# State-space mixer, attention over a context, and mixture-of-experts block

A Trainium2 kernel in raw Bass, and a series of changes to it. Each change is traced through the code, then its result is given.

The kernel runs three stages, `mixer`, `attention` and `experts`, over a residual held in `acc`. Across the stages the sync engine issues the DMAs, the tensor engine multiplies and transposes into PSUM, the scalar and vector engines evacuate and combine, and GpSimd does memsets, low parts and powers. In `mixer`, weight chunks pass through `w_raw` into `w_hi` and `w_lo`, and the steps of four groups by four token blocks run in hardware loops. In `attention`, several batch rows are in flight: `for_max` and `row_max` find the score maxima of a later row, `turn_max` and `negate_max` prepare them, `store_max` writes them into `q_rows`, and `shifted`, `exponential` and `times_values` then form the softmax. Within a stage, ordering between engines comes from counted semaphores, raised by `then_inc` or `sem_inc` and awaited with `wait_ge` or `pe_wait`.

## The inputs

The reference program's inputs, by name, type and shape:

~~~text
x: float32 [16, 128, 256]
ctx_512: float32 [16, 128, 64]
L0_attn_W_in: float32 [9248, 256]
L0_attn_conv_w: float32 [512, 1, 4]
L0_attn_conv_b: float32 [512]
L0_attn_A_log: float32 [32]
L0_attn_D_param: float32 [512]
L0_attn_dt_bias: float32 [32]
L0_attn_W_out: float32 [256, 512]
L0_ffn_gate: float32 [8, 256]
L0_ffn_expert_bias: float32 [8]
L0_ffn_w1: float32 [8, 128, 256]
L0_ffn_w2: float32 [8, 256, 128]
L0_ffn_w3: float32 [8, 128, 256]
L0_ffn_shared_w1: float32 [128, 256]
L0_ffn_shared_w2: float32 [256, 128]
L0_ffn_shared_w3: float32 [128, 256]
~~~

## The kernel

This version passes the check below. Parts that the changes do not touch are left out, as marked.

~~~python
from contextlib import ExitStack
import concourse.bass as bass
from concourse import mybir
ALU = mybir.AluOpType
ACT = mybir.ActivationFunctionType
AX = mybir.AxisListType
F32 = mybir.dt.float32
F32R = mybir.dt.float32r
F16 = mybir.dt.float16
BF16 = mybir.dt.bfloat16
P = 128
BATCH, L, DM, DCTX = 16, 128, 256, 64
KT = DM // P
H, HD, NST = 32, 16, 128
DI = H * HD
GROUPS = DI // P
SLOTS = H // GROUPS
TB = 4
TOK = BATCH // TB * L
NB = BATCH // TB
STEPS = GROUPS * TB
CHUNKS = 1 + SLOTS
NEVER = -1e30
EXPERTS = 8
EPS = 1e-5
PAIRS = 14
def makers(nc, ctx):
    names = {}
    def sb(name, shape, dt):
        return ctx.enter_context(nc.sbuf_tensor(name, shape, dt))
    def ps(name, shape, dt=F32):
        return ctx.enter_context(nc.psum_tensor(name, shape, dt))
    def sem(name):
        if name not in names:
            names[name] = ctx.enter_context(nc.semaphore(name))
        return names[name]
# ... lines 37 to 48 left out
def mixer(nc, io, acc, moments):
    with ExitStack() as ctx:
        sb, ps, sem = makers(nc, ctx)
        xt_hi = sb("xt_hi", [P, KT, TB, TOK], F32R)
        xt_lo = sb("xt_lo", [P, KT, TB, TOK], F32R)
        w_raw = sb("w_raw", [P, CHUNKS, KT, 2 * P], F32)
        w_hi = sb("w_hi", [P, CHUNKS, KT, 2 * P], F32R)
        w_lo = sb("w_lo", [P, CHUNKS, KT, 2 * P], F32R)
        wdt = sb("wdt", [P, KT, H], F32)
        wo = sb("wo", [P, GROUPS, DM], F32)
        cw = sb("cw", [P, GROUPS, 5], F32)
        dskip = sb("dskip", [P, GROUPS], F32)
        dtb = sb("dtb", [P, 2], F32)
        ident = sb("ident", [P, P], F32)
        ones = sb("ones", [P, TOK], F32)
        spare = sb("spare_mx", [P, 4], F32)
# ... lines 65 to 73 left out
        th_gate = sb("th_gate", [P, TOK], F32)
        th_val = sb("th_val", [P, TOK], F32)
        gate2 = sb("gate2", [P, 2, TOK], F32)
        val_t = sb("val_t", [P, TOK], F32)
        val_pad = sb("val_pad", [P, 2, NB, 4, 2 * HD], F32)
        skip = sb("skip", [P, TOK], F32)
        yg = sb("yg", [P, TOK], F32)
        dz = sb("dz", [P, 6, TOK], F32)
        dpos = sb("dpos", [P, 3, TOK], BF16)
        stats = sb("stats0", [P, NB, 6], F32)
        block_mv = sb("block_mv0", [P, NB, 2], F32)
        pring = [ps(f"pring{i}", [P, TOK]) for i in range(3)]
        pscore = [ps(f"pscore{i}", [P, TOK]) for i in range(2)]
        pdecay = [ps(f"pdecay{i}", [P, 4, L]) for i in range(2)]
        py = ps("py", [P, TOK])
        order = ["val", "gate", "B0", "C0", "B1", "C1", "B2", "C2", "O0", "O1", "B3", "C3", "T"]
# ... lines 90 to 92 left out
        def consumed(eng, name, n):
            i = order.index(name) - 3
            m = n if i >= 0 else n - 1
            was = order[i % len(order)]
            if was == "val":
                eng.wait_ge(sem("conv_step"), 4 * m + 4)
            elif was == "gate":
                eng.wait_ge(sem("gate_silu"), m + 2)
            elif was[0] == "B":
                eng.wait_ge(sem("b_evac"), 8 * m + int(was[1]) + 2)
            elif was[0] == "C":
                eng.wait_ge(sem("c_evac"), 8 * m + int(was[1]) + 3)
            elif was[0] == "O":
                eng.wait_ge(sem("acc_add"), 2 * m + int(was[1]) + 1)
            else:
                eng.wait_ge(sem("val_pad"), m + 2)
        mean_var, rstd, expo = moments
        cum_d = nc.dram_tensor("cum_scratch", (3, TB, H, TOK), BF16, kind="Internal").ap()
        def grp_prev(n):
            return ((n + STEPS - 1) // TB) % GROUPS
        def tb_prev(n):
            return (n + STEPS - 1) % TB
        block = ctx.enter_context(nc.Block())
        @block.sync
        def _(sp):
            sp.dma_start(wdt[:], io["wdt"]).then_inc(sem("in_wdt"), 16)
            for t in range(TB):
                sp.dma_start(xt_raw[:, :, t, :], io["xt"][:, :, t, :]).then_inc(sem(f"in_xt{t}"), 16)
            sp.dma_start(dtb[:], io["dtb"]).then_inc(sem("in_dtb"), 16)
            def load_chunk(c):
                sp.dma_start(w_raw[:, c], io["w_in"][0, :, c]).then_inc(sem(f"in_w{c}"), 16)
            load_chunk(0)
            for t, name in ((cw, "cw"), (pair, "pair"), (ident, "ident")):
                sp.dma_start(t[:], io[name]).then_inc(sem("in_early"), 16)
            load_chunk(1)
            load_chunk(2)
            for par in range(2):
                sp.dma_start(em[:, par].rearrange("p q b n -> p (q b n)"), io["em_const"]).then_inc(sem("decay_const"), 16)
                sp.dma_start(ew[:, par], io["ew_const"]).then_inc(sem("decay_const"), 16)
            load_chunk(3)
            load_chunk(4)
            for c in range(5, CHUNKS):
                load_chunk(c)
            sp.wait_ge(sem("piece"), 3)
            for p in range(3):
                sp.dma_start(cum_d[p].rearrange("t h n -> (t h) n"), dpos[:, p, :]).then_inc(sem("cum_out"), 16)
            sp.wait_ge(sem("cum_out"), 48)
            sp.wait_ge(sem("decay_const"), 64)
            def load_pieces(tb, quad, par):
                src = cum_d[:, bass.ds(tb, 1), bass.ds(4 * quad, 4), :]
                sp.dma_start(ew[0:12, par, :],
                             src.rearrange("p t q n -> (p t) q n")).then_inc(sem(f"pieces{par}"), 16)
                sp.dma_start(em[32:35, par].rearrange("p q b n -> p q (b n)"),
                             src.rearrange("p t q n -> (p t) q n")).then_inc(sem(f"pieces{par}"), 16)
            for par in range(2):
                load_pieces(0, par, par)
            for t, name in ((dskip, "dskip"), (wo, "wo"), (expo, "expo")):
                sp.dma_start(t[:], io[name]).then_inc(sem("in_late"), 16)
            sp.dma_start(acc[:], io["x"]).then_inc(sem("in_x"), 16)
            def next_pieces(n):
                tb, grp = n % TB, n // TB
                for par in range(2):
                    sp.wait_ge(sem("decay_mm"), 8 * n + 4 * par - 4)
                    load_pieces(tb, grp * 2 + par, par)
            with sp.Fori(0, GROUPS - 1) as g:
                for c in range(CHUNKS):
                    sp.wait_ge(sem("w_ready"), CHUNKS * g + c + 1)
                    sp.dma_start(w_raw[:, c].rearrange("p k n -> p (k n)"),
                                 io["w_in"][bass.ds(g + 1, 1), :, c].rearrange("g p k n -> (g p) (k n)")).then_inc(sem(f"in_w{c}"), 16)
                with sp.Fori(1, TB + 1) as t:
                    next_pieces(g * TB + t)
            with sp.Fori(STEPS - TB + 1, STEPS) as n:
                next_pieces(n)
        @block.gpsimd
        def _(pool):
            def lo_part(g, c):
                pool.wait_ge(sem("w_hi"), CHUNKS * g + c + 1)
                nc.gpsimd.tensor_tensor(w_lo[:, c], w_raw[:, c], w_hi[:, c].bitcast(F32), ALU.subtract).then_inc(sem("w_ready"), 1)
            nc.gpsimd.memset(ones[:], 1.0).then_inc(sem("ones"), 1)
            for t in (bt[:, 1], ct[:, 1], val_pad[:], val_t[:], gate2[:], decay[:, 1]):
                nc.gpsimd.memset(t, 0.0).then_inc(sem("zeroed"), 1)
            nc.gpsimd.memset(spare[:, 0:1], 0.0).then_inc(sem("b_evac"), 1)
            nc.gpsimd.memset(spare[:, 1:2], 0.0).then_inc(sem("c_evac"), 2)
            nc.gpsimd.memset(spare[:, 2:3], 0.0).then_inc(sem("mixed"), 4)
            nc.gpsimd.memset(spare[:, 3:4], 0.0).then_inc(sem("val_pad"), 1)
            for c in range(CHUNKS):
                lo_part(0, c)
            with pool.Fori(1, GROUPS) as g:
                for c in range(CHUNKS):
                    lo_part(g, c)
            pool.wait_ge(sem("in_late"), 48)
            for t in range(TB - 1):
                pool.wait_ge(sem("ln_var"), t + 1)
                r = rstd[:, t * NB:t * NB + NB]
                nc.gpsimd.tensor_tensor(r, r, expo[:, 0:NB], ALU.pow).then_inc(sem("ln_rstd"), 1)
        @block.scalar
        def _(act):
            for t in range(TB):
                act.wait_ge(sem(f"in_xt{t}"), 16)
                nc.scalar.copy(xt_hi[:, :, t, :], xt_raw[:, :, t, :]).then_inc(sem("xt_hi"), 1)
            def hi_part(g, c, first=False):
                act.wait_ge(sem(f"in_w{c}"), 16 * g + 16)
                if not first:
                    if c == 0:
                        act.wait_ge(sem("gate_proj"), TB * g)
                    else:
                        act.wait_ge(sem("c_proj"), (TB * g - 1) * SLOTS + c)
                nc.scalar.copy(w_hi[:, c], w_raw[:, c]).then_inc(sem("w_hi"), 1)
            hi_part(0, 0, True)
            hi_part(0, 1, True)
            act.wait_ge(sem("in_dtb"), 16)
            nc.scalar.activation(dz[:, 5, 0:1], dtb[:, 1:2], ACT.Exp).then_inc(sem("rate"), 1)
            act.wait_ge(sem("dt_abs"), 1)
            nc.scalar.activation(dz[:, 2, :], dz[:, 1, :], ACT.Exp, scale=-1.0).then_inc(sem("dt_log"), 1)
            act.wait_ge(sem("dt_log"), 1)
            nc.scalar.activation(dz[:, 3, :], dz[:, 2, :], ACT.Ln, bias=1.0).then_inc(sem("dt_log"), 1)
            for c in range(2, CHUNKS):
                hi_part(0, c, True)
            nc.scalar.activation(dz[:, 5, 1:2], dz[:, 5, 0:1], ACT.Exp).then_inc(sem("decay_exp"), 2)
            def decays(n, e):
                par = e // 4
                act.wait_ge(sem("decay_mm"), 8 * n + e + 1)
                if e % 4 == 0:
                    act.wait_ge(sem("mixed"), 8 * n + 4 * par + 1)
                nc.scalar.activation(decay[:, par, :, e % 4, :], pdecay[e % 2][:], ACT.Exp).then_inc(sem("decay_exp"), 1)
            def evac_b(n, s):
                act.wait_ge(sem("b_proj"), 8 * n + s + 1)
                act.wait_ge(sem("score_mm"), 8 * n + s + 1)
                nc.scalar.copy(bt[:, s % 2, 0], bank[f"B{s}"][:]).then_inc(sem("b_hi"), 1)
            def evac_c(n, s):
                act.wait_ge(sem("c_proj"), 8 * n + s + 1)
                nc.scalar.copy(ct[:, s % 2, 0], bank[f"C{s}"][:]).then_inc(sem("c_hi"), 1)
            def step(n, refill=None):
                decays(n, 0)
                decays(n, 1)
                act.wait_ge(sem("gate_proj"), n + 1)
                act.wait_ge(sem("gate_silu"), n + 1)
                nc.scalar.activation(th_gate[:], bank["gate"][:], ACT.Tanh, scale=0.5).then_inc(sem("gate_tanh"), 1)
                act.wait_ge(sem("conv_step"), 4 * n + 4)
                act.wait_ge(sem("val_silu"), n + 1)
                nc.scalar.activation(th_val[:], conv_h[:].rearrange("p b n -> p (b n)"), ACT.Tanh).then_inc(sem("val_tanh"), 1)
                if refill is not None:
                    hi_part(refill, 0)
                evac_b(n, 0)
                decays(n, 2)
                evac_c(n, 0)
                decays(n, 3)
                evac_b(n, 1)
                if refill is not None:
                    hi_part(refill, 1)
                evac_c(n, 1)
                decays(n, 4)
                evac_b(n, 2)
                evac_c(n, 2)
                decays(n, 5)
                evac_b(n, 3)
                decays(n, 6)
                evac_c(n, 3)
                if refill is not None:
                    hi_part(refill, 2)
                    hi_part(refill, 3)
                decays(n, 7)
                for s in range(4, SLOTS):
                    evac_b(n, s)
                    if refill is not None:
                        hi_part(refill, s)
                    evac_c(n, s)
                if refill is not None:
                    hi_part(refill, SLOTS)
            with act.Fori(0, GROUPS - 1) as g:
                with act.Fori(0, TB - 1) as t:
                    step(g * TB + t)
                step(g * TB + TB - 1, g + 1)
            with act.Fori(STEPS - TB, STEPS) as n:
                step(n)
        @block.vector
        def _(dve):
            dve.sem_inc(sem("gate_silu"), 1)
            dve.sem_inc(sem("val_silu"), 1)
            for t in range(TB):
                dve.wait_ge(sem("xt_hi"), t + 1)
                nc.vector.tensor_tensor(xt_lo[:, :, t, :], xt_raw[:, :, t, :], xt_hi[:, :, t, :].bitcast(F32), ALU.subtract).then_inc(sem("xt_lo"), 1)
            dve.wait_ge(sem("dt_mm"), 1)
            dve.wait_ge(sem("in_dtb"), 16)
            nc.vector.tensor_scalar(dz[:, 0, :], pscore[0][:], dtb[:, 0:1], None, ALU.add).then_inc(sem("dt_z"), 1)
            dve.wait_ge(sem("dt_z"), 1)
            nc.vector.scalar_tensor_tensor(out=dz[:, 1, :], in0=dz[:, 0, :], scalar=-1.0, in1=dz[:, 0, :],
# ... lines 280 to 307 left out
            def weigh(n, s):
                m = 8 * n + s + 1
                par = (s // 4) % 2
                dve.wait_ge(sem("score_mm"), m + 2)
                if s in (0, 4):
                    dve.wait_ge(sem("decay_exp"), 8 * n + 5 + 4 * par + 1)
                    dve.wait_ge(sem("y_mm"), 2 * n + par + 1)
                nc.vector.tensor_tensor(mt[:, par, s % 4], pscore[(s + 1) % 2][:],
                                        decay[:, par, s % 4].rearrange("p b n -> p (b n)"), ALU.mult).then_inc(sem("mixed"), 1)
            def skip_and_gate(n):
                dve.wait_ge(sem("in_late"), 48)
                dve.wait_ge(sem("y_mm"), 2 * n + 2)
                nc.vector.scalar_tensor_tensor(out=skip[:], in0=val_t[:], scalar=dskip[:, bass.ds(grp_prev(n), 1)], in1=py[:],
                                               op0=ALU.mult, op1=ALU.add).then_inc(sem("skip_add"), 1)
                dve.wait_ge(sem("skip_add"), n + 1)
                dve.wait_ge(sem("out_mm"), 2 * n + 1)
                nc.vector.scalar_tensor_tensor(out=yg[:], in0=skip[:], scalar=0.5, in1=gate2[:, bass.ds((n + 1) % 2, 1), :].rearrange("p o n -> p (o n)"),
                                               op0=ALU.mult, op1=ALU.mult).then_inc(sem("gated"), 1)
            def add_out(n, half):
                b0 = tb_prev(n) * NB + 2 * half
                a = acc[:, bass.ds(b0, 2), :]
                dve.wait_ge(sem("in_x"), 16)
                dve.wait_ge(sem("out_mm"), 2 * n + half + 2)
                nc.vector.tensor_tensor(a, bank[f"O{half}"][:].rearrange("p (b m) -> p b m", b=2), a, ALU.add).then_inc(sem("acc_add"), 1)
            def low_b(n, s):
                dve.wait_ge(sem("b_hi"), 8 * n + s + 1)
                nc.vector.tensor_tensor(bt[:, s % 2, 1], bank[f"B{s}"][:], bt[:, s % 2, 0], ALU.subtract).then_inc(sem("b_evac"), 1)
            def low_c(n, s):
                dve.wait_ge(sem("c_hi"), 8 * n + s + 1)
                nc.vector.tensor_tensor(ct[:, s % 2, 1], bank[f"C{s}"][:], ct[:, s % 2, 0], ALU.subtract).then_inc(sem("c_evac"), 1)
            def norm_block(n, part):
                if part == 0:
                    dve.wait_ge(sem("acc_add"), 2 * n + 2)
                norm_part(nc, dve, sem, acc, stats, block_mv, mean_var, rstd, n - (STEPS - TB + 1), part)
            def step(n, norm=False):
                g = n // TB
                v = bank["val"][:].rearrange("p (b n) -> p b n", b=NB)
                dve.wait_ge(sem("val_proj"), n + 1)
                nc.vector.tensor_scalar(conv_h[:], v, cw[:, bass.ds(g, 1), 3], cw[:, bass.ds(g, 1), 4], ALU.mult, ALU.add).then_inc(sem("conv_step"), 1)
                weigh(n, -1)
                for k in range(1, 4):
                    dve.wait_ge(sem("conv_step"), 4 * n + k)
                    nc.vector.scalar_tensor_tensor(out=conv_h[:, :, k:], in0=v[:, :, :L - k], scalar=cw[:, bass.ds(g, 1), 3 - k],
                                                   in1=conv_h[:, :, k:], op0=ALU.mult, op1=ALU.add).then_inc(sem("conv_step"), 1)
                dve.wait_ge(sem("gate_tanh"), n + 1)
                nc.vector.scalar_tensor_tensor(out=gate2[:, bass.ds(n % 2, 1), :].rearrange("p o n -> p (o n)"), in0=th_gate[:], scalar=1.0, in1=bank["gate"][:],
                                               op0=ALU.add, op1=ALU.mult).then_inc(sem("gate_silu"), 1)
                skip_and_gate(n)
                low_b(n, 0)
                dve.wait_ge(sem("val_tanh"), n + 1)
                nc.vector.scalar_tensor_tensor(out=val_t[:], in0=th_val[:], scalar=1.0, in1=conv_h[:].rearrange("p b n -> p (b n)"),
                                               op0=ALU.add, op1=ALU.mult).then_inc(sem("val_silu"), 1)
                low_c(n, 0)
                low_b(n, 1)
                low_c(n, 1)
                weigh(n, 0)
                low_b(n, 2)
                low_c(n, 2)
                weigh(n, 1)
                add_out(n, 0)
                add_out(n, 1)
                low_b(n, 3)
                low_c(n, 3)
                weigh(n, 2)
                dve.wait_ge(sem("val_turned"), n + 1)
                t = bank["T"][:].rearrange("p (b q r d) -> p b q r d", b=NB, q=4, r=2)
                for par in range(2):
                    c = nc.vector.tensor_copy(val_pad[:, par, :, :, par * HD:par * HD + HD], t[:, :, :, par, :])
                c.then_inc(sem("val_pad"), 1)
                for s in range(4, SLOTS):
                    low_b(n, s)
                    low_c(n, s)
                    weigh(n, s - 1)
                    if norm:
                        norm_block(n, s - 4)
            with dve.Fori(0, STEPS - TB + 1) as n:
                step(n)
            with dve.Fori(STEPS - TB + 1, STEPS) as n:
                step(n, norm=True)
            weigh(STEPS, -1)
            skip_and_gate(STEPS)
            add_out(STEPS, 0)
            add_out(STEPS, 1)
        @block.tensor
        def _(pe):
            pe.sem_inc(sem("score_mm"), 1)
            pe.sem_inc(sem("y_mm"), 1)
            pe.sem_inc(sem("out_mm"), 1)
            pe.wait_ge(sem("in_wdt"), 16)
            for t in range(TB):
                pe.wait_ge(sem(f"in_xt{t}"), 16)
                for k in range(KT):
                    mm = nc.tensor.matmul(pscore[0][32 * t:32 * t + H, :], wdt[:, k, :], xt_raw[:, k, t, :],
                                          start=(k == 0), stop=(k == KT - 1), skip_group_check=True)
            mm.then_inc(sem("dt_mm"), 1)
            pe.wait_ge(sem("zeroed"), 7)
            pe.wait_ge(sem("xt_lo"), TB)
# ... lines 405 to 425 left out
            def decay_sums(n, e):
# ... lines 427 to 431 left out
                nc.tensor.matmul(pdecay[e % 2][:, :, 0:2 * PAIRS], pair[:, 0:P], pair[:, P:].rearrange("p (q n) -> p q n", q=4),
                                 start=False, stop=True, skip_group_check=True).then_inc(sem("decay_mm"), 1)
            def outputs(n, par):
                pe.wait_ge(sem("mixed"), 8 * n + 4 * par + 9)
# ... lines 436 to 438 left out
                for b in range(NB):
                    for q in range(4):
                        cols = slice(b * L, b * L + L)
                        mm = nc.tensor.matmul(py[32 * q:32 * q + 32, cols], val_pad[:, par, b, q, :], mt[:, par, q, cols],
                                              start=(par == 0 and b == 0), stop=(par == 1), skip_group_check=True)
                mm.then_inc(sem("y_mm"), 1)
            def out_project(n, last=False):
                pe.wait_ge(sem("in_late"), 48)
                pe.wait_ge(sem("gated"), n + 1)
                for half in range(2):
                    if not last:
                        consumed(pe, f"O{half}", n)
                    for b in range(2):
                        c = (2 * half + b) * L
                        mm = nc.tensor.matmul(bank[f"O{half}"][:, b * DM:b * DM + DM], yg[:, c:c + L],
                                              wo[:, bass.ds(grp_prev(n), 1), :].rearrange("p o m -> p (o m)"), start=True, stop=True)
                    mm.then_inc(sem("out_mm"), 1)
            def turn_values(n):
                consumed(pe, "T", n)
                pe.wait_ge(sem("val_silu"), n + 2)
                for b in range(NB):
                    mm = nc.tensor.transpose(bank["T"][:, b * L:b * L + L], val_t[:, b * L:b * L + L], ident[:])
                mm.then_inc(sem("val_turned"), 1)
            with pe.Fori(0, STEPS) as n:
                project(n, "val", 0, 0, "val_proj")
# ... lines 464 to 491 left out
def attention(nc, io, acc, moments, small, w_up, w_gate, w_down):
    with ExitStack() as ctx:
# ... lines 494 to 517 left out
        block = ctx.enter_context(nc.Block())
        @block.sync
        def _(sp):
            sp.dma_start(ctx_t[:], io["ctx_t"]).then_inc(sem("in_ctx"), 16)
            sp.dma_start(ident[:], io["ident"]).then_inc(sem("in_ident"), 16)
            sp.dma_start(ident16[:], io["ident16"]).then_inc(sem("in_ident"), 16)
            sp.wait_ge(sem("k_zero"), TB)
            for kv in range(4):
                sp.dma_start(k_rows[96 + 8 * kv:97 + 8 * kv, :, :, kv, :], io["ones16"]).then_inc(sem("k_load"), 16)
            for j, part in enumerate((0, 0, 1)):
                sp.wait_ge(sem("ctx_lo" if part else "ctx_hi"), 2 if part else 1)
                for kv in range(4):
                    r = 32 * j + 8 * kv
                    sp.dma_start(k_rows[r:r + 8, :, :, kv, :].rearrange("d b t n -> d (b t) n"), ctx_parts[8 * kv:8 * kv + 8, part]).then_inc(sem("k_load"), 16)
            def load_values(b, slot):
                sp.dma_start(vals[:, slot], io["vals"][bass.ds(b, 1)].rearrange("b p h d -> p (b h) d")).then_inc(sem(f"vals{slot}"), 16)
            def store_max(b, slot):
                sp.wait_ge(sem("neg_max"), b + 1)
                sp.dma_start(q_rows[96::8, bass.ds(b, 1)].rearrange("p o t g n -> p (o t g n)"), neg_mx[:, slot]).then_inc(sem(f"max_row{slot}"), 16)
            load_values(0, 0)
            load_values(1, 1)
            store_max(0, 0)
            store_max(1, 1)
            for i, w in enumerate(("w_up", "w_gate", "w_down")):
                sp.dma_start(w_raw[:, i], io[w]).then_inc(sem(f"in_{w}"), 16)
            for name in ("router", "ebias", "earlier", "s_up", "s_down"):
                sp.dma_start(small[name][:], io[name]).then_inc(sem("in_small"), 16)
            def supply(b, slot):
                store_max(b, slot)
                sp.wait_ge(sem("av_mm"), 2 * b)
                load_values(b, slot)
            with sp.Fori(1, BATCH // 2) as i:
                for slot in range(2):
                    supply(2 * i + slot, slot)
        @block.gpsimd
        def _(pool):
            for t in range(TB):
                nc.gpsimd.memset(k_rows[:, t * NB:t * NB + NB].rearrange("p b t k n -> p (b t k n)").bitcast(F32), 0.0).then_inc(sem("k_zero"), 1)
                if t == 0:
                    nc.gpsimd.memset(q_parts[:, :, :, 3, :].rearrange("p b i c -> p (b i) c"), 0.0).then_inc(sem("q_zero"), 1)
            pool.wait_ge(sem("last_var"), 1)
            r = rstd[:, BATCH - NB:]
            nc.gpsimd.tensor_tensor(r, r, expo[:, 0:NB], ALU.pow).then_inc(sem("last_rstd"), 1)
            pool.wait_ge(sem("ctx_hi"), 1)
            nc.gpsimd.tensor_tensor(ctx_parts[:, 1, BATCH:], ctx_t[:, BATCH:], ctx_parts[:, 0, BATCH:], ALU.subtract).then_inc(sem("ctx_lo"), 1)
            for i, (name, w) in enumerate((("w_up", w_up), ("w_gate", w_gate), ("w_down", w_down))):
                pool.wait_ge(sem(f"in_{name}"), 16)
                nc.gpsimd.tensor_copy(w[:], w_raw[:, i]).then_inc(sem("w_bf16"), 1)
            pool.wait_ge(sem("w_bf16"), 3)
            pool.wait_ge(sem("in_small"), 16 * 5)
            for t in range(TB - 1):
                pool.wait_ge(sem("ln_var"), t + 1)
                r = rstd[:, t * NB:t * NB + NB]
                nc.gpsimd.tensor_tensor(r, r, expo[:, 0:NB], ALU.pow).then_inc(sem("ln_rstd"), 1)
        @block.scalar
        def _(act):
            def evac_turned(b):
                act.wait_ge(sem("q_turn_mm"), b + 1)
                nc.scalar.copy(q_rows[:, b].rearrange("p t g n -> p (t g) n"), turned[b % 4]).then_inc(sem("q_rows_even"), 1)
            for b in range(BATCH):
                if b >= BATCH - NB:
                    act.wait_ge(sem("last_x"), b - (BATCH - NB) + 1)
                if b >= SLOTS:
                    act.wait_ge(sem("q_turn_mm"), b - SLOTS + 1)
                nc.scalar.copy(q_parts[:, b % SLOTS, :, 0:3:2, :],
                               acc[:, b].rearrange("p (i c) -> p i c", c=32).unsqueeze(2).broadcast_to([P, 8, 2, 32])).then_inc(sem("q_hi"), 1)
                if b % 2 == 0 and b >= 2:
                    evac_turned(b - 2)
            evac_turned(BATCH - 2)
            act.wait_ge(sem("in_ident"), 32)
            nc.scalar.activation(spare[0:1, 0:1], ident16[0:1, 0:1], ACT.Exp).then_inc(sem("probs"), 4)
            nc.scalar.copy(spare[0:1, 1:2], ident16[0:1, 0:1]).then_inc(sem("out_evac"), 1)
            def negate_max(b, slot):
                act.wait_ge(sem("mx_turn"), b + 1)
                nc.scalar.mul(neg_mx[:, slot], pmx_t, -1.0).then_inc(sem("neg_max"), 1)
            def exponential(b, i):
                act.wait_ge(sem("tr_mm"), 8 * b + i + 1)
                act.wait_ge(sem("av_mm"), 2 * b + i // 4 + 1)
                nc.scalar.activation(probs[:, i], ptr[i % 4][:], ACT.Exp, scale=float(8.0 ** -0.5)).then_inc(sem("probs"), 1)
            def evac_out(b, t):
                act.wait_ge(sem("av_mm"), 2 * b + t + 3)
                nc.scalar.copy(out_t[:, t], pout[:]).then_inc(sem("out_evac"), 1)
            def row(b, slot, first=False, last=False):
                exponential(b, 0)
                exponential(b, 1)
                if not last:
                    negate_max(b + 1, 1 - slot)
                if not first:
                    evac_out(b - 1, 1)
                for i in range(2, 6):
                    exponential(b, i)
                evac_out(b, 0)
                exponential(b, 6)
                exponential(b, 7)
            negate_max(0, 0)
            row(0, 0, first=True)
            with act.Fori(0, BATCH // 2 - 1) as i:
                row(2 * i + 1, 1)
                row(2 * i + 2, 0)
            row(BATCH - 1, 1, last=True)
            evac_out(BATCH - 1, 1)
        @block.vector
        def _(dve):
# ... lines 621 to 624 left out
            dve.wait_ge(sem("ctx_hi"), 1)
            nc.vector.tensor_tensor(ctx_parts[:, 1, 0:BATCH], ctx_t[:, 0:BATCH], ctx_parts[:, 0, 0:BATCH], ALU.subtract).then_inc(sem("ctx_lo"), 1)
            def evac_turned(b):
                dve.wait_ge(sem("q_turn_mm"), b + 1)
                nc.vector.tensor_copy(q_rows[:, b].rearrange("p t g n -> p (t g) n"), turned[b % 4]).then_inc(sem("q_rows_odd"), 1)
            def row_max(b, slot, i, banks=pmax):
                dve.wait_ge(sem("max_mm"), 8 * b + i + 1)
                nc.vector.tensor_reduce(mx[:, slot, :, i], banks[i % len(banks)][:].rearrange("p (k n) -> p k n", k=4), AX.X, ALU.max).then_inc(sem("max_red"), 1)
            for b in range(BATCH):
                if b == BATCH - NB:
                    dve.wait_ge(sem("last_x"), NB)
                dve.wait_ge(sem("q_hi"), b + 1)
                nc.vector.tensor_tensor(q_parts[:, b % SLOTS, :, 1, :], acc[:, b].rearrange("p (i c) -> p i c", c=32), q_parts[:, b % SLOTS, :, 0, :],
                                        ALU.subtract).then_inc(sem("q_lo"), 1)
                if b == NB:
                    dve.wait_ge(sem("last_rstd"), 1)
                    for r in range(BATCH - NB, BATCH):
                        normalise_row(nc, acc, mean_var, rstd, r).then_inc(sem("last_x"), 1)
                if b % 2 == 1 and b >= 3:
                    evac_turned(b - 2)
                if b >= BATCH - 3:
                    for i in range(2):
                        row_max(0, 0, 2 * (b - (BATCH - 3)) + i)
            row_max(0, 0, 6)
            row_max(0, 0, 7)
            evac_turned(BATCH - 1)
            pturn4 = pturn[:].rearrange("p (g k c) -> p g k c", g=4, k=4)
            def invert_sums(b, t):
                dve.wait_ge(sem("turn_mm"), 2 * b + t + 1)
                nc.vector.reciprocal(rsum[:, t], pturn4[:, :, :, 8]).then_inc(sem("rsum"), 1)
            def divide(b, t):
                dve.wait_ge(sem("rsum"), 2 * b + t + 1)
                nc.vector.tensor_tensor(att[:, t].rearrange("p (g k d) -> p g k d", k=4, g=4), pturn4[:, :, :, 0:8],
                                        rsum[:, t].unsqueeze(3).broadcast_to([P, 4, 4, 8]), ALU.mult).then_inc(sem("att"), 1)
            def add_heads(b, t):
                dve.wait_ge(sem("att"), 2 * b + t + 2)
                x = acc[:, bass.ds(b, 1), t * P:t * P + P]
                nc.vector.tensor_tensor(x, x, att[:, t].unsqueeze(1), ALU.add).then_inc(sem("x_add"), 1)
            for i in range(8):
                row_max(1, 1, i, banks=pmax + ptr[2:4])
            plan = "M0 /0' M1 +0' M2 M3 s1' M4 /1' M5 +1' M6 M7 s0".split()
            def row(b, slot, first=False, ahead=True):
                for what in plan:
                    n, r = int(what[1]), b - what.endswith("'")
                    if what[0] == "M" and ahead:
                        if n == 0:
                            dve.wait_ge(sem("mx_turn"), b + 1)
                        row_max(b + 2, slot, n)
                    elif what[0] == "M":
                        i = 8 * (b - (BATCH - 2)) + n
                        if i == 0:
                            dve.wait_ge(sem("x_add"), 2 * (BATCH - NB))
                        if i < 4 * (TB - 1):
                            norm_part(nc, dve, sem, acc, stats, block_mv, mean_var, rstd, i // 4, i % 4)
                    elif what[0] != "M" and not (first and what.endswith("'")):
                        {"s": invert_sums, "/": divide, "+": add_heads}[what[0]](r, n)
# ... lines 681 to 693 left out
        def _(pe):
# ... lines 695 to 698 left out
            def for_max(b, i, first=False, banks=pmax):
                t, g = i // 4, i % 4
                q = q_rows[:, bass.ds(b, 1), t, g, :].rearrange("p o n -> p (o n)")
                k = k_rows[:, bass.ds(b, 1), t].rearrange("p o k n -> p (o k n)")
                pe_wait(pe, sem("max_red"), 8 * b + i - len(banks) + 1)
                if i == 1 and not first:
                    pe.wait_ge(sem("neg_max"), b)
                nc.tensor.matmul(banks[i % len(banks)][:], q, k, start=True, stop=True).then_inc(sem("max_mm"), 1)
            def shifted(b, slot, i):
                t, kv = i // 4, i % 4
                if i == 0:
                    pe.wait_ge(sem(f"max_row{slot}"), 16 * (b // 2) + 16)
                q = q_rows[:, bass.ds(b, 1), t].rearrange("p o g n -> p (o g n)")
                k = k_rows[:, bass.ds(b, 1), t, kv, :].rearrange("p o n -> p (o n)")
                pe.wait_ge(sem("probs"), 8 * b + i + 1)
                nc.tensor.matmul(ptr[i % 4][:], k, q, start=True, stop=True).then_inc(sem("tr_mm"), 1)
            def times_values(b, slot, t):
                pe.wait_ge(sem("probs"), 8 * b + 4 * t + 8)
                pe.wait_ge(sem(f"vals{slot}"), 16 * (b // 2) + 16)
                pe.wait_ge(sem("out_evac"), 2 * b + t + 1)
                for kv in range(4):
                    mm = nc.tensor.matmul(pout[32 * kv:32 * kv + 32, :], vals[:, slot, 4 * t + kv, :], probs[:, 4 * t + kv],
                                          start=True, stop=True, skip_group_check=True)
                mm.then_inc(sem("av_mm"), 1)
            def turn_out(b, t):
                pe.wait_ge(sem("out_evac"), 2 * b + t + 2)
                pe.wait_ge(sem("att"), 2 * b + t + 1)
                for g in range(4):
                    mm = nc.tensor.transpose(pturn[:, g * L:g * L + L], out_t[:, t, g * L:g * L + L], ident[:])
                mm.then_inc(sem("turn_mm"), 1)
            def turn_max(b, slot):
                pe.wait_ge(sem("max_red"), 8 * b + 8)
                nc.tensor.transpose(pmx_t, mx[:, slot].rearrange("p k i -> p (k i)"), ident[:]).then_inc(sem("mx_turn"), 1)
            pe.wait_ge(sem("q_zero"), 1)
            for b in range(BATCH):
                pe.wait_ge(sem("q_lo"), b + 1)
                if b >= 4:
                    pe.wait_ge(sem("q_rows_odd" if b % 2 else "q_rows_even"), (b - 4) // 2 + 1)
                for i in range(8):
                    mm = nc.tensor.transpose(turned[b % 4][:, i, :], q_parts[:, b % SLOTS, i].rearrange("p j c -> p (j c)"), ident16[:])
                mm.then_inc(sem("q_turn_mm"), 1)
                if b >= BATCH - 4:
                    if b == BATCH - 4:
                        pe.wait_ge(sem("k_load"), 16 * 16)
                    for i in range(2):
                        for_max(0, 2 * (b - (BATCH - 4)) + i, first=True)
            pe.wait_ge(sem("q_rows_even"), BATCH // 2)
            pe.wait_ge(sem("q_rows_odd"), BATCH // 2)
            turn_max(0, 0)
            for i in range(8):
                for_max(1, i, banks=pmax + ptr[2:4])
            plan = "F0 D0 X0 F1 A1' D1 F2 D2 F3 T1' D3 F4 D4 F5 A0 D5 F6 D6 F7 T0 D7".split()
            def row(b, slot, first=False, ahead=True, last=False):
                for what in plan:
                    n, before = int(what[1]), what.endswith("'")
                    if first and before:
                        continue
                    if what[0] == "F":
                        shifted(b, slot, n)
                    elif what[0] == "D" and ahead:
                        for_max(b + 2, n)
                    elif what[0] == "X" and not last:
                        turn_max(b + 1, 1 - slot)
                    elif what[0] == "A":
                        times_values(b - before, slot ^ before, n)
                    elif what[0] == "T":
                        turn_out(b - before, n)
            row(0, 0, first=True)
# ... lines 767 to 777 left out
def normalise_row(nc, acc, mean_var, rstd, b):
    x = acc[:, bass.ds(b, 1), :]
    return nc.vector.tensor_scalar(x, x, mean_var[:, bass.ds(b, 1), 0], rstd[:, bass.ds(b, 1)], ALU.subtract, ALU.mult)
# ... lines 781 to 808 left out
def experts(nc, io, acc, moments, small, w_up, w_gate, w_down):
    with ExitStack() as ctx:
# ... lines 811 to 838 left out
        weight_d = nc.dram_tensor("weight_scratch", (TB, EXPERTS * TOK), F32, kind="Internal").ap()
        U = EXPERTS + 1
        def unit(t, e):
            return TB + EXPERTS * t + e
        block = ctx.enter_context(nc.Block())
        @block.sync
        def _(sp):
            sp.wait_ge(sem("weight_t"), 1)
            sp.dma_start(weight_d.rearrange("t (e n) -> (t e) n", n=L), weight_t[:]).then_inc(sem("weight_out"), 16)
            sp.wait_ge(sem("weight_out"), 16)
            def spread(t, slot):
                for h in range(2):
                    n = EXPERTS // 2 * TOK
                    sp.dma_start(weight_b[:, slot, 4 * h:4 * h + 4, :].rearrange("p e n -> p (e n)"),
                                 weight_d[t, h * n:h * n + n].partition_broadcast(P)).then_inc(sem(f"weight_b{slot}{h}"), 16)
            spread(0, 0)
            spread(1, 1)
            for t in range(2, TB):
                sp.wait_ge(sem("scaled0"), EXPERTS // 2 * (t - 1))
                sp.wait_ge(sem("scaled1"), EXPERTS // 2 * (t - 1))
                spread(t, t % 2)
            for t in range(TB):
                sp.wait_ge(sem("final"), NB * t + NB)
                sp.dma_start(io["out"][t * NB:t * NB + NB].rearrange("b p m -> p b m"), acc[:, t * NB:t * NB + NB, :]).then_inc(sem("out_d"), 16)
            sp.wait_ge(sem("out_d"), 16 * TB)
        @block.gpsimd
        def _(pool):
            def last_norm(t):
                r = slice(t * NB, t * NB + NB)
                pool.wait_ge(sem("ln3_var"), t + 1)
                nc.gpsimd.tensor_tensor(rstd3[:, r], rstd3[:, r], expo[:, 0:NB], ALU.pow).then_inc(sem("ln3_rstd"), 1)
                pool.wait_ge(sem("ln3_rstd"), t + 1)
                pool.wait_ge(sem("ln3_mean"), t + 1)
                nc.gpsimd.tensor_tensor(shift3[:, r], neg_mean3[:, r], rstd3[:, r], ALU.mult).then_inc(sem("ln3_shift"), 1)
            pool.wait_ge(sem("ln_var"), 1)
            r = rstd[:, BATCH - NB:]
            nc.gpsimd.tensor_tensor(r, r, expo[:, 0:NB], ALU.pow).then_inc(sem("ln_rstd"), 1)
            pool.wait_ge(sem("xt"), TB * KT)
            for t in range(TB):
                for e in range(1, EXPERTS, 2):
                    if e % 4 == 1:
                        pool.wait_ge(sem(f"weight_b{t % 2}{e // 4}"), 16 * (t // 2) + 16)
                    pool.wait_ge(sem("gate_mm"), unit(t, e) - 3)
                    nc.gpsimd.tensor_tensor(xe[:, e % 4], xt[:, :, t, :], weight_b[:, t % 2, e].unsqueeze(1).broadcast_to([P, KT, TOK]),
                                            ALU.mult).then_inc(sem("scaled1"), 1)
                if t > 0:
                    last_norm(t - 1)
            last_norm(TB - 1)
# ... lines 887 to 1113 left out
def lay_out(inputs):
# ... lines 1115 to 1122 left out
    W = f("L0_attn_W_in")
# ... lines 1124 to 1141 left out
    return {
# ... lines 1143 to 1151 left out
        "ebias": np.tile(f("L0_ffn_expert_bias")[None], (P, 1)),
        "earlier": np.tile(np.arange(EXPERTS, 0, -1, dtype=np.float32)[None], (P, 1)),
# ... lines 1154 to 1162 left out
        "dtb": np.ascontiguousarray(np.tile(np.stack([f("L0_attn_dt_bias")[heads], f("L0_attn_A_log")[heads]], 1), (TB, 1))),
# ... lines 1164 to 1168 left out
def kernel(**inputs):
# ... lines 1170 to 1173 left out
    for name, a in lay_out(inputs).items():
        arrays["in_" + name] = a
        io[name] = nc.dram_tensor("in_" + name, a.shape, mybir.dt.from_np(a.dtype), kind="ExternalInput").ap()
    io["out"] = nc.dram_tensor("out", (BATCH, L, DM), F32, kind="ExternalOutput").ap()
# ... lines 1178 to 1181 left out
~~~

## The check

Each version is built for the chip and then run in the instruction-level simulator with its race detector on. The run must end, and the outputs must be finite and agree with the reference within bounds. A version can fail by a data race (a PSUM bank conflict among them), a semaphore race, a deadlock, NaN or inf, wrong values, a read of memory that it has not written, or a refusal by the build. The simulator fills memory that was never written with NaN and refuses most reads of bytes that still belong to an earlier tile.

## Change 1, to the kernel above

~~~diff
--- before.py
+++ after.py
@@ -661,7 +661,7 @@
                 x = acc[:, bass.ds(b, 1), t * P:t * P + P]
                 nc.vector.tensor_tensor(x, x, att[:, t].unsqueeze(1), ALU.add).then_inc(sem("x_add"), 1)
             for i in range(8):
-                row_max(1, 1, i, banks=pmax + ptr[2:4])
+                row_max(1, 1, i, banks=pmax + ptr[0:2])
             plan = "M0 /0' M1 +0' M2 M3 s1' M4 /1' M5 +1' M6 M7 s0".split()
             def row(b, slot, first=False, ahead=True):
                 for what in plan:
@@ -746,7 +746,7 @@
             pe.wait_ge(sem("q_rows_odd"), BATCH // 2)
             turn_max(0, 0)
             for i in range(8):
-                for_max(1, i, banks=pmax + ptr[2:4])
+                for_max(1, i, banks=pmax + ptr[0:2])
             plan = "F0 D0 X0 F1 A1' D1 F2 D2 F3 T1' D3 F4 D4 F5 A0 D5 F6 D6 F7 T0 D7".split()
             def row(b, slot, first=False, ahead=True, last=False):
                 for what in plan:
~~~

The scores of batch row 1 are now written by `for_max` and reduced by `row_max` through `pmax + ptr[0:2]` in place of `pmax + ptr[2:4]`. Two things are to be checked: whether `for_max` and `row_max` name the same bank for every `i`, and whether `row_max` has finished with `ptr[0]` before `shifted(0, 0, 0)` writes it.

Both engines index the new list with `i % len(banks)`. Of the eight PSUM banks `ptr` takes four and `pout` and `pturn` one each, which leaves two for `pmax`; the list has four entries. For `i` of 2 and 6 both sides name `ptr[0]`, for 3 and 7 `ptr[1]`. The names agree.

After `for_max(1, 7)` the tensor engine goes to `F0`, and `shifted(0, 0, 0)` writes `ptr[0]`. It waits for `max_row0` at 16, which rests on `turn_max(0, 0)` and so on `max_red` at 8, and for `probs` at 1. The largest `max_red` wait before it is in `for_max(1, 7)`: 8 + 7 - 4 + 1 = 12, which covers `row_max(1, 1, 3)`.

`row_max(1, 1, 6)` reads `ptr[0]` and raises `max_red` to 15. Waits for 15 and 16 stand in `D0` and `X0`, behind `F0`. The matmul may therefore write `ptr[0]` while the vector engine reduces it. The Trainium skill's PSUM page calls that a bank collision, which the hardware does not arbitrate: a data race.

Verdict: it fails with a data race.

Result: the version failed with a data race.

~~~text
PsumBankConflict: PSUM bank conflict (core 0): DVE READ(bank_at2) and the earlier PE WRITE(bank_at2) both use PSUM bank 2, partitions 0-31, and nothing orders them: the earlier instruction is PE instruction #4347 and engine DVE is only synchronized with PE instructions through #4345. Two engines may not access one 2048-byte PSUM bank within the same 32-partition quadrant at the same time, reads included and whether or not their bytes overlap (here partitions 0-127 on PE and 0-127 on DVE): the bank is one single-ported RAM per partition and the hardware does not arbitrate. On trn2 the NEFF runs to completion and NRT reports TRAINIUM_NC_ERROR_TYPE_PSUM_COLLISION (NRT_EXEC_COMPLETED_WITH_ERR, code 1004), a colliding read can return corrupted data and a colliding Activation or DVE write is mostly dropped; measured for every pairing of a PE write, an Activation read or write and a DVE read or write in one block, clean across quadrants and across banks. Order the two with a semaphore wait, or put them on different banks. (neuron-cc's scheduler fences such pairs, in a pass concourse does not run; Tile serializes the accesses to each PSUM bank.)
[cut]
~~~

## Change 2, to the kernel above

~~~diff
--- before.py
+++ after.py
@@ -521,7 +521,7 @@
             sp.dma_start(ctx_t[:], io["ctx_t"]).then_inc(sem("in_ctx"), 16)
             sp.dma_start(ident[:], io["ident"]).then_inc(sem("in_ident"), 16)
             sp.dma_start(ident16[:], io["ident16"]).then_inc(sem("in_ident"), 16)
-            sp.wait_ge(sem("k_zero"), TB)
+            sp.wait_ge(sem("zeros"), TB + 1)
             for kv in range(4):
                 sp.dma_start(k_rows[96 + 8 * kv:97 + 8 * kv, :, :, kv, :], io["ones16"]).then_inc(sem("k_load"), 16)
             for j, part in enumerate((0, 0, 1)):
@@ -552,9 +552,9 @@
         @block.gpsimd
         def _(pool):
             for t in range(TB):
-                nc.gpsimd.memset(k_rows[:, t * NB:t * NB + NB].rearrange("p b t k n -> p (b t k n)").bitcast(F32), 0.0).then_inc(sem("k_zero"), 1)
+                nc.gpsimd.memset(k_rows[:, t * NB:t * NB + NB].rearrange("p b t k n -> p (b t k n)").bitcast(F32), 0.0).then_inc(sem("zeros"), 1)
                 if t == 0:
-                    nc.gpsimd.memset(q_parts[:, :, :, 3, :].rearrange("p b i c -> p (b i) c"), 0.0).then_inc(sem("q_zero"), 1)
+                    nc.gpsimd.memset(q_parts[:, :, :, 3, :].rearrange("p b i c -> p (b i) c"), 0.0).then_inc(sem("zeros"), 1)
             pool.wait_ge(sem("last_var"), 1)
             r = rstd[:, BATCH - NB:]
             nc.gpsimd.tensor_tensor(r, r, expo[:, 0:NB], ALU.pow).then_inc(sem("last_rstd"), 1)
@@ -729,7 +729,7 @@
             def turn_max(b, slot):
                 pe.wait_ge(sem("max_red"), 8 * b + 8)
                 nc.tensor.transpose(pmx_t, mx[:, slot].rearrange("p k i -> p (k i)"), ident[:]).then_inc(sem("mx_turn"), 1)
-            pe.wait_ge(sem("q_zero"), 1)
+            pe.wait_ge(sem("zeros"), 2)
             for b in range(BATCH):
                 pe.wait_ge(sem("q_lo"), b + 1)
                 if b >= 4:
~~~

The semaphores `k_zero` and `q_zero` are merged into one, `zeros`, with the sync engine waiting for `TB + 1` and the tensor engine for 2. Two things are to be checked: whether a count of 2 on `zeros` means that the memset of `q_parts` is done, and whether a count of `TB + 1` means that every memset of `k_rows` is done.

GpSimd issues five memsets that raise `zeros` by 1 each: `k_rows` for `t` 0, then `q_parts`, then `k_rows` for `t` 1, 2 and 3. The Trainium skill's TensorEngine page gives each Q7 core a strict first-in, first-out queue, and its GPSIMD page says that an instruction completes when all eight cores are done and their writes have drained. A later memset cannot complete on every core before an earlier one has, so the increments come in program order. Count 2 is the completion of the `q_parts` memset, and the transposes that read its block 3 come after `pe.wait_ge(sem("zeros"), 2)`.

The sync engine waits for `TB + 1`, which is 5. The memsets give 4 from `k_rows` and 1 from `q_parts`, so 5 is reached only when all five are complete, in whatever order. The sixteen DMAs into `k_rows` are issued after that.

No memset among the five waits for anything, so neither wait can close a circle, and both buffers are zeroed before use.

Verdict: it passes the check.

Result: the version passed the check.

## Change 3, to the kernel above

~~~diff
--- before.py
+++ after.py
@@ -601,7 +601,8 @@
                 exponential(b, 0)
                 exponential(b, 1)
                 if not last:
-                    negate_max(b + 1, 1 - slot)
+                    if not first:
+                        negate_max(b + 1, 1 - slot)
                 if not first:
                     evac_out(b - 1, 1)
                 for i in range(2, 6):
~~~

The scalar engine's `row` no longer calls `negate_max(b + 1, 1 - slot)` when `first` is set. Two things are to be checked: whether `neg_mx[:, 1]` still receives the negated maxima of batch row 1 before `store_max(1, 1)` sends them, and whether `neg_max` still reaches 2 without needing work that itself waits for that count.

`negate_max` is called for row 0 before the first `row`. Inside `row(0, 0, first=True)` the call for row 1 is now skipped, and the next one is in `row(1, 1)`, where `b + 1` is 2 and the slot 0. Row 1's maxima are turned by `turn_max(1, 1)` but never reach `neg_mx[:, 1]`. `neg_max` stands at 1, and `store_max(1, 1)` waits for 2.

The only source of a second increment is therefore `negate_max(2, 0)`. It lies behind `exponential(0, 2)`, which needs `tr_mm` at 3. `F0` and `F1` bring `tr_mm` to 2; the third comes from `F2`. In the tensor engine's plan `D1` stands before `F2`, and `for_max(2, 1)` executes `pe.wait_ge(sem("neg_max"), b)` with `b` of 2.

So the tensor engine waits for `neg_max` at 2, the scalar engine for the `tr_mm` behind it, and the second `neg_max` lies behind that scalar wait. The vector engine stops as well, at `row_max(2, 0, 1)`, which needs `max_mm` at 18 and has 17. The circle is closed: deadlock.

Verdict: it deadlocks.

Result: the version deadlocked.

~~~text
DeadlockException: Deadlock detected!
simulate(): machine quiescent with 32 timeline(s) still parked — deadlock:
  core 0 I-1791: parked on SemWait { wait: SyncWait { sync_type: semaphore, id: 177, ant_name: Some("neg_max"), wait_mode: sem_ge_imm, wait_value: Some(2), wait_reg: None }, receive_overhead_ns: 0 }
  core 0 I-1861: parked on SemWait { wait: SyncWait { sync_type: semaphore, id: 180, ant_name: Some("in_w_up"), wait_mode: sem_ge_imm, wait_value: Some(16), wait_reg: None }, receive_overhead_ns: 35 }
  core 0 I-1863: parked on DeviceAcquire { device: Engine { engine: Pool, component: WAIT_STAGE }, role: OTHER, parts: DeviceParts { mask: 65535, mode: 0 } }
  core 0 I-1865: parked on DeviceAcquire { device: Engine { engine: Pool, component: WAIT_STAGE }, role: OTHER, parts: DeviceParts { mask: 65535, mode: 0 } }
[cut]
~~~

## Change 4, to the kernel above

~~~diff
--- before.py
+++ after.py
@@ -601,7 +601,8 @@
                 exponential(b, 0)
                 exponential(b, 1)
                 if not last:
-                    negate_max(b + 1, 1 - slot)
+                    if not first:
+                        negate_max(b + 1, 1 - slot)
                 if not first:
                     evac_out(b - 1, 1)
                 for i in range(2, 6):
@@ -610,6 +611,7 @@
                 exponential(b, 6)
                 exponential(b, 7)
             negate_max(0, 0)
+            negate_max(1, 1)
             row(0, 0, first=True)
             with act.Fori(0, BATCH // 2 - 1) as i:
                 row(2 * i + 1, 1)
@@ -642,11 +644,9 @@
                         normalise_row(nc, acc, mean_var, rstd, r).then_inc(sem("last_x"), 1)
                 if b % 2 == 1 and b >= 3:
                     evac_turned(b - 2)
-                if b >= BATCH - 3:
+                if b >= BATCH - 4:
                     for i in range(2):
-                        row_max(0, 0, 2 * (b - (BATCH - 3)) + i)
-            row_max(0, 0, 6)
-            row_max(0, 0, 7)
+                        row_max(0, 0, 2 * (b - (BATCH - 4)) + i)
             evac_turned(BATCH - 1)
             pturn4 = pturn[:].rearrange("p (g k c) -> p g k c", g=4, k=4)
             def invert_sums(b, t):
@@ -661,7 +661,7 @@
                 x = acc[:, bass.ds(b, 1), t * P:t * P + P]
                 nc.vector.tensor_tensor(x, x, att[:, t].unsqueeze(1), ALU.add).then_inc(sem("x_add"), 1)
             for i in range(8):
-                row_max(1, 1, i, banks=pmax + ptr[2:4])
+                row_max(1, 1, i, banks=pmax + ptr[0:2])
             plan = "M0 /0' M1 +0' M2 M3 s1' M4 /1' M5 +1' M6 M7 s0".split()
             def row(b, slot, first=False, ahead=True):
                 for what in plan:
@@ -746,7 +746,8 @@
             pe.wait_ge(sem("q_rows_odd"), BATCH // 2)
             turn_max(0, 0)
             for i in range(8):
-                for_max(1, i, banks=pmax + ptr[2:4])
+                for_max(1, i, banks=pmax + ptr[0:2])
+            turn_max(1, 1)
             plan = "F0 D0 X0 F1 A1' D1 F2 D2 F3 T1' D3 F4 D4 F5 A0 D5 F6 D6 F7 T0 D7".split()
             def row(b, slot, first=False, ahead=True, last=False):
                 for what in plan:
@@ -757,7 +758,7 @@
                         shifted(b, slot, n)
                     elif what[0] == "D" and ahead:
                         for_max(b + 2, n)
-                    elif what[0] == "X" and not last:
+                    elif what[0] == "X" and not (first or last):
                         turn_max(b + 1, 1 - slot)
                     elif what[0] == "A":
                         times_values(b - before, slot ^ before, n)
~~~

Row 1's `turn_max` and `negate_max` move ahead of the first `row`, its extra score banks become `ptr[0:2]`, and row 0's `row_max` calls start one iteration earlier. Two things are to be checked: whether `negate_max(0, 0)` has read `pmx_t` before `turn_max(1, 1)` overwrites it, and whether `row_max` has finished with `ptr[0:2]` before `shifted` writes there.

On the tensor engine `for_max(1, 1)` executes `pe.wait_ge(sem("neg_max"), b)` with `b` of 1, and `turn_max(1, 1)` follows it in program order. Count 1 is raised by `negate_max(0, 0)` when its read of `pmx_t` is complete. The overwrite comes after that read.

`turn_max(1, 1)` also waits for `max_red` at 8 * 1 + 8 = 16, the count of `row_max(1, 1, 7)`. It stands before `row(0, 0, first=True)`, so `F0` and `F1` write `ptr[0]` and `ptr[1]` only after every reduction of row 1. Both engines use the list `pmax + ptr[0:2]`.

`X0` is dropped from the first `row` on the tensor engine and the matching `negate_max` on the scalar engine, so `mx_turn` and `neg_max` still count one per row; `for_max(2, 1)` gets its 2 with no `exponential` needed. Row 0's reductions run two per turn for `b` from 12 to 15, beside `for_max(0, …)`. At `b` of 12 `q_lo` reaches 13 before `row_max(0, 0, 0)` waits, so the tensor engine can proceed.

Verdict: it passes the check.

Result: the version passed the check.

## Change 5, on top of change 2

~~~diff
--- before.py
+++ after.py
@@ -55,7 +55,7 @@
         w_hi = sb("w_hi", [P, CHUNKS, KT, 2 * P], F32R)
         w_lo = sb("w_lo", [P, CHUNKS, KT, 2 * P], F32R)
         wdt = sb("wdt", [P, KT, H], F32)
-        wo = sb("wo", [P, GROUPS, DM], F32)
+        wo_parts = sb("wo_parts", [P, 2, GROUPS, DM], F16)
         cw = sb("cw", [P, GROUPS, 5], F32)
         dskip = sb("dskip", [P, GROUPS], F32)
         dtb = sb("dtb", [P, 2], F32)
@@ -77,9 +77,10 @@
         val_t = sb("val_t", [P, TOK], F32)
         val_pad = sb("val_pad", [P, 2, NB, 4, 2 * HD], F32)
         skip = sb("skip", [P, TOK], F32)
-        yg = sb("yg", [P, TOK], F32)
+        y_parts = sb("y_parts", [P, 2, TOK], F16)
         dz = sb("dz", [P, 6, TOK], F32)
         dpos = sb("dpos", [P, 3, TOK], BF16)
+        wo = dz[:, 0:2, :].rearrange("p i n -> p (i n)").rearrange("p (g m) -> p g m", g=GROUPS)
         stats = sb("stats0", [P, NB, 6], F32)
         block_mv = sb("block_mv0", [P, NB, 2], F32)
         pring = [ps(f"pring{i}", [P, TOK]) for i in range(3)]
@@ -107,6 +108,8 @@
             else:
                 eng.wait_ge(sem("val_pad"), m + 2)
         mean_var, rstd, expo = moments
+        def chunk_loaded(c):
+            return sem("in_w" + ("0", "1", "2", "34", "34", "56", "56", "78", "78")[c])
         cum_d = nc.dram_tensor("cum_scratch", (3, TB, H, TOK), BF16, kind="Internal").ap()
         def grp_prev(n):
             return ((n + STEPS - 1) // TB) % GROUPS
@@ -120,7 +123,7 @@
                 sp.dma_start(xt_raw[:, :, t, :], io["xt"][:, :, t, :]).then_inc(sem(f"in_xt{t}"), 16)
             sp.dma_start(dtb[:], io["dtb"]).then_inc(sem("in_dtb"), 16)
             def load_chunk(c):
-                sp.dma_start(w_raw[:, c], io["w_in"][0, :, c]).then_inc(sem(f"in_w{c}"), 16)
+                sp.dma_start(w_raw[:, c], io["w_in"][0, :, c]).then_inc(chunk_loaded(c), 16)
             load_chunk(0)
             for t, name in ((cw, "cw"), (pair, "pair"), (ident, "ident")):
                 sp.dma_start(t[:], io[name]).then_inc(sem("in_early"), 16)
@@ -191,7 +194,7 @@
                 act.wait_ge(sem(f"in_xt{t}"), 16)
                 nc.scalar.copy(xt_hi[:, :, t, :], xt_raw[:, :, t, :]).then_inc(sem("xt_hi"), 1)
             def hi_part(g, c, first=False):
-                act.wait_ge(sem(f"in_w{c}"), 16 * g + 16)
+                act.wait_ge(chunk_loaded(c), (16 * g + 16) * (1 if c < 3 else 2))
                 if not first:
                     if c == 0:
                         act.wait_ge(sem("gate_proj"), TB * g)
@@ -209,6 +212,12 @@
             for c in range(2, CHUNKS):
                 hi_part(0, c, True)
             nc.scalar.activation(dz[:, 5, 1:2], dz[:, 5, 0:1], ACT.Exp).then_inc(sem("decay_exp"), 2)
+            act.wait_ge(sem("in_late"), 48)
+            nc.scalar.copy(wo_parts[:, 0], wo).then_inc(sem("wo_hi"), 1)
+            def high_y(n):
+                act.wait_ge(sem("gated"), n + 1)
+                act.wait_ge(sem("out_mm"), 2 * n + 1)
+                nc.scalar.copy(y_parts[:, 0], skip[:]).then_inc(sem("y_hi"), 1)
             def decays(n, e):
                 par = e // 4
                 act.wait_ge(sem("decay_mm"), 8 * n + e + 1)
@@ -236,6 +245,7 @@
                 evac_b(n, 0)
                 decays(n, 2)
                 evac_c(n, 0)
+                high_y(n)
                 decays(n, 3)
                 evac_b(n, 1)
                 if refill is not None:
@@ -265,6 +275,7 @@
                 step(g * TB + TB - 1, g + 1)
             with act.Fori(STEPS - TB, STEPS) as n:
                 step(n)
+            high_y(STEPS)
         @block.vector
         def _(dve):
             dve.sem_inc(sem("gate_silu"), 1)
@@ -320,9 +331,11 @@
                 nc.vector.scalar_tensor_tensor(out=skip[:], in0=val_t[:], scalar=dskip[:, bass.ds(grp_prev(n), 1)], in1=py[:],
                                                op0=ALU.mult, op1=ALU.add).then_inc(sem("skip_add"), 1)
                 dve.wait_ge(sem("skip_add"), n + 1)
-                dve.wait_ge(sem("out_mm"), 2 * n + 1)
-                nc.vector.scalar_tensor_tensor(out=yg[:], in0=skip[:], scalar=0.5, in1=gate2[:, bass.ds((n + 1) % 2, 1), :].rearrange("p o n -> p (o n)"),
+                nc.vector.scalar_tensor_tensor(out=skip[:], in0=skip[:], scalar=0.5, in1=gate2[:, bass.ds((n + 1) % 2, 1), :].rearrange("p o n -> p (o n)"),
                                                op0=ALU.mult, op1=ALU.mult).then_inc(sem("gated"), 1)
+            def low_y(n):
+                dve.wait_ge(sem("y_hi"), n + 1)
+                nc.vector.tensor_tensor(y_parts[:, 1], skip[:], y_parts[:, 0], ALU.subtract).then_inc(sem("y_lo"), 1)
             def add_out(n, half):
                 b0 = tb_prev(n) * NB + 2 * half
                 a = acc[:, bass.ds(b0, 2), :]
@@ -358,6 +371,7 @@
                 nc.vector.scalar_tensor_tensor(out=val_t[:], in0=th_val[:], scalar=1.0, in1=conv_h[:].rearrange("p b n -> p (b n)"),
                                                op0=ALU.add, op1=ALU.mult).then_inc(sem("val_silu"), 1)
                 low_c(n, 0)
+                low_y(n)
                 low_b(n, 1)
                 low_c(n, 1)
                 weigh(n, 0)
@@ -386,6 +400,7 @@
                 step(n, norm=True)
             weigh(STEPS, -1)
             skip_and_gate(STEPS)
+            low_y(STEPS)
             add_out(STEPS, 0)
             add_out(STEPS, 1)
         @block.tensor
@@ -443,15 +458,16 @@
                                               start=(par == 0 and b == 0), stop=(par == 1), skip_group_check=True)
                 mm.then_inc(sem("y_mm"), 1)
             def out_project(n, last=False):
-                pe.wait_ge(sem("in_late"), 48)
-                pe.wait_ge(sem("gated"), n + 1)
+                pe.wait_ge(sem("wo_lo"), 1)
+                pe.wait_ge(sem("y_lo"), n + 1)
                 for half in range(2):
                     if not last:
                         consumed(pe, f"O{half}", n)
                     for b in range(2):
                         c = (2 * half + b) * L
-                        mm = nc.tensor.matmul(bank[f"O{half}"][:, b * DM:b * DM + DM], yg[:, c:c + L],
-                                              wo[:, bass.ds(grp_prev(n), 1), :].rearrange("p o m -> p (o m)"), start=True, stop=True)
+                        for i, (py_, pw) in enumerate(((0, 0), (0, 1), (1, 0))):
+                            mm = nc.tensor.matmul(bank[f"O{half}"][:, b * DM:b * DM + DM], y_parts[:, py_, c:c + L],
+                                                  wo_parts[:, pw, bass.ds(grp_prev(n), 1), :].rearrange("p o m -> p (o m)"), start=(i == 0), stop=(i == 2))
                     mm.then_inc(sem("out_mm"), 1)
             def turn_values(n):
                 consumed(pe, "T", n)
~~~

The output projection becomes three F16 products from `y_parts` and `wo_parts`, `wo` moves into `dz`, and chunk loads are counted through `chunk_loaded`. Two things are to be checked: whether the refills of `w_raw` increment the semaphores that `hi_part` now waits for, and whether `wo_parts[:, 1]` is written and `wo_lo` incremented before `out_project` needs them.

`hi_part(0, 3, True)` waits for `in_w34` at 32, and the first loads of chunks 3 and 4 give 16 each. `hi_part(1, 3)` asks for 64, yet the refill still ends in `.then_inc(sem(f"in_w{c}"), 16)` and raises `in_w3`. `in_w34` stays at 32, so the first refilled step, `n` of 3, cannot get past chunk 3.

`wo_parts` is declared by this diff, so every write to it stands here. There is one: `nc.scalar.copy(wo_parts[:, 0], wo)`, which raises `wo_hi`. Part 1 gets no low half, and no instruction raises `wo_lo` for it. `out_project(0)` begins with `pe.wait_ge(sem("wo_lo"), 1)` and stays there at count 0.

`out_mm` is 1 from `pe.sem_inc`, and `add_out(0, 0)` on the vector engine needs 2, which only `out_project(0)` supplies. The vector engine never reaches step 1, whose `gated` at 2 the scalar engine's `high_y(1)` awaits. Step 3 is out of reach, so the `wo_lo` wait is met before the refill fault: deadlock.

Verdict: it deadlocks.

Result: the version deadlocked.

~~~text
DeadlockException: Deadlock detected!
simulate(): machine quiescent with 6 timeline(s) still parked — deadlock:
  The program has branches, so an instruction said to be still to come may never run.
  Core 0: PE is stuck at I-1505 (RegisterAlu, just before kernel.py:469): wo_lo (Sem175) is 0 and must be >= 1. Nothing found on this core adds to it under that name.
  Core 0: ACT is stuck at I-444 (EventSemaphore, just before kernel.py:230): b_proj (Sem149) is 3 and must be >= 4. PE I-1384 (Matmult, kernel.py:429) adds 1 on each pass of its loop, and PE is stuck in that loop at I-1505; 7 more instructions would add to it.
[cut]
~~~
